# A change to a kernel

A Trainium2 kernel in Tile for eight cores. Each change is traced through the code before it is run; then its result is given, and at the end why.

## The inputs

From the reference program:

~~~python
kernel_name = 'mk_adj_ffn_d1_adj_r2_c0cf47'
_drawn_inputs = setup_float32
def setup_float32(seed: int=0):
    np.random.seed(seed)
    _w = jnp.asarray
    def _rec_inputs():
        import jax
        import jax.numpy as jnp
        _gk = jax.random.key(0)
        x = 7.22e-05 + 1 * jax.random.normal(jax.random.fold_in(_gk, 1), (64, 128, 512), jnp.float32)
        _a = jax.random.bernoulli(jax.random.fold_in(_gk, 2), 0.125, (64, 128, 128))
        _a = jnp.logical_or(_a, jnp.swapaxes(_a, -1, -2))
        _a = jnp.logical_or(_a, jnp.eye(128, dtype=bool))
        _af = _a.astype(jnp.float32)
        _af = _af * jax.random.uniform(jax.random.fold_in(_gk, 3), (64, 128, 128), jnp.float32, 0.05, 4.42607)
        adj = _af
        return (x, adj)
    x, adj = _rec_inputs()
    def _L0_gnn_setup():
        import jax, jax.numpy as jnp
        import numpy as np
        NUM_HEADS = 16
        key = jax.random.key(0)
        ks = jax.random.split(key, 7)
        B, N, D = (16, 256, 512)
        return {'x': jax.random.normal(ks[0], (B, N, D), dtype=jnp.float32), 'spatial_encoding': jax.random.normal(ks[1], (B, N, N), dtype=jnp.float32), 'edge_encoding': jax.random.normal(ks[2], (B, N, N), dtype=jnp.float32), 'Wq': jax.random.normal(ks[3], (D, D), dtype=jnp.float32) * D ** (-0.5), 'Wk': jax.random.normal(ks[4], (D, D), dtype=jnp.float32) * D ** (-0.5), 'Wv': jax.random.normal(ks[5], (D, D), dtype=jnp.float32) * D ** (-0.5), 'Wo': jax.random.normal(ks[6], (D, D), dtype=jnp.float32) * D ** (-0.5)}
    _L0_gnn_all = _L0_gnn_setup()
    _L0_gnn_in = {k: v for k, v in _L0_gnn_all.items() if k in ('Wq', 'Wk', 'Wv', 'Wo')}
    del _L0_gnn_all
    def _L0_ffn_setup():
        import jax, jax.numpy as jnp
        import numpy as np
        B, S, D, E, K = (4, 1024, 512, 8, 2)
        EPS, W_THRES, TEMP = (0.0001, 0.1, 1.0)
        key = jax.random.key(0)
        k1, k2, k3, k4, k5 = jax.random.split(key, 5)
        x = jax.random.normal(k1, (B, S, D), dtype=jnp.float32)
        gate_W = jax.random.normal(k2, (D, E), dtype=jnp.float32) * 0.02
        gate_b = jnp.zeros((E,), dtype=jnp.float32)
        expert_W = jax.random.normal(k3, (E, D, D), dtype=jnp.float32) * 0.02
        expert_b = jnp.zeros((E, D), dtype=jnp.float32)
        return {'x': x, 'gate_W': gate_W, 'gate_b': gate_b, 'expert_W': expert_W, 'expert_b': expert_b}
    _L0_ffn_all = _L0_ffn_setup()
    _L0_ffn_in = {k: v for k, v in _L0_ffn_all.items() if k in ('gate_W', 'gate_b', 'expert_W', 'expert_b')}
    del _L0_ffn_all
    return {'x': x, 'adj': adj, 'L0_gnn_Wq': _L0_gnn_in['Wq'], 'L0_gnn_Wk': _L0_gnn_in['Wk'], 'L0_gnn_Wv': _L0_gnn_in['Wv'], 'L0_gnn_Wo': _L0_gnn_in['Wo'], 'L0_ffn_gate_W': _L0_ffn_in['gate_W'], 'L0_ffn_gate_b': _L0_ffn_in['gate_b'], 'L0_ffn_expert_W': _L0_ffn_in['expert_W'], 'L0_ffn_expert_b': _L0_ffn_in['expert_b']}
def setup_float32(seed=0):
    import zlib
    import numpy as np
    out = dict(_drawn_inputs(seed))
    spreads = {'L0_ffn_gate_b': (0.0, 0.1), 'L0_ffn_expert_b': (0.0, 0.1)}
    factors = {}
    for name, (base, spread) in spreads.items():
        noise = np.random.default_rng([zlib.crc32(name.encode()), seed]).standard_normal(out[name].shape)
        drawn = base * np.exp(spread * noise) if base else spread * noise
        out[name] = jnp.asarray(drawn.astype(out[name].dtype))
    for name, factor in factors.items():
        out[name] = (out[name] * factor).astype(out[name].dtype)
    return out
def setup_inputs():
    return {k: jnp.asarray(v).astype(jnp.bfloat16) for k, v in setup_float32(0).items()}
~~~

## The kernel

This version passes the check below.

~~~python
import numpy as np
import ml_dtypes
from concourse import mybir
import concourse.bass as bass
from concourse.libnrt import (
    PhysicalAddress,
    get_dma_mask_from_physical,
    logical_to_physical_core_id,
)
BF = mybir.dt.bfloat16
F32 = mybir.dt.float32
U32 = mybir.dt.uint32
ALU = mybir.AluOpType
ACT = mybir.ActivationFunctionType
AX = mybir.AxisListType
ENG = mybir.EngineType
NB = 8
GROUPS = ()
CAP = 4
I32 = mybir.dt.int32
EPS = 1e-4
WTH = 0.1
def input_shard_spec():
    m = ("core_a", "core_b", "hbm")
    return {"x": (m, None, None), "adj": (m, None, None)}
def kernel(tc, ins, outs):
    nc = tc.nc
    out = outs[0]
    x, adj = ins["x"], ins["adj"]
    pid_sp = nc.sync.partition_id()
    is0 = pid_sp == 0
    bf = ml_dtypes.bfloat16
    ident_np = np.eye(128, dtype=np.float32).astype(bf)
    sel_np = np.zeros((128, 4, 128), np.float32)
    for i in range(4):
        for g in range(4):
            sel_np[32 * i + g, g, :] = 1.0
    blk_np = np.zeros((128, 32), np.float32)
    for p in range(128):
        blk_np[p, p % 32] = 2.0
    const_np = np.concatenate(
        [ident_np, blk_np.astype(bf), sel_np.reshape(128, 512).astype(bf)], axis=1
    )
    const_d = nc.inline_tensor(const_np)
    tri_np = np.concatenate(
        [np.triu(np.ones((128, 128), np.float32), 1), np.ones((128, 128), np.float32)], axis=1
    ).astype(bf)
    tri_d = nc.inline_tensor(tri_np)
    NTM = 2 * CAP + 7
    tl = np.arange(NTM, dtype=np.float32)
    row = np.concatenate([
        np.tile(128.0 * np.arange(CAP), 8),
        np.repeat(tl, 8),
        128.0 * CAP * np.arange(8),
        tl,
    ]).astype(np.float32)
    cf_d = nc.inline_tensor(np.tile(row, (128, 1)))
    NCF = row.shape[0]
    with (
        tc.tile_pool(name="cst", bufs=1) as cst,
        tc.tile_pool(name="sb", bufs=2) as sb,
        tc.tile_pool(name="small", bufs=2) as sm,
        tc.tile_pool(name="psS", bufs=1, space=bass.MemoryType.PSUM) as psS,
        tc.tile_pool(name="psM", bufs=1, space=bass.MemoryType.PSUM) as psM,
        tc.tile_pool(name="psF", bufs=1, space=bass.MemoryType.PSUM) as psF,
        tc.tile_pool(name="psT", bufs=1, space=bass.MemoryType.PSUM) as psT,
        tc.tile_pool(name="psO", bufs=1, space=bass.MemoryType.PSUM) as psO,
    ):
        const = cst.tile([128, 672], BF, name="const")
        xs = [cst.tile([128, 2, 512], BF, name=f"xs{p}") for p in range(4)]
        adjs = cst.tile([128, NB, 128], BF, name="adjs")
        adjR = [cst.tile([128, 4, 4, 128], BF, name=f"adjR{h}") for h in range(2)]
        adjT = [None] * NB
        wraw = [cst.tile([128, 4, 512], BF, name=f"wraw{i}") for i in range(3)]
        wraw.append(wraw[0])
        wT = [cst.tile([128, 4, 512], BF, name=f"wT{i}") for i in range(4)]
        ew = cst.tile([128, 4, 8 * 512], BF, name="ew")
        tri = cst.tile([128, 256], BF, name="tri")
        cf = cst.tile([128, NCF], F32, name="cf")
        zero = cst.tile([128, 512], BF, name="zero")
        recv = nc.dram_tensor("recv", [NB, 7, 128, 512], BF)
        class Group:
            pass
        groups = []
        for gi, (s0, ns) in enumerate(GROUPS):
            G = Group()
            G.i, G.s0, G.ns, G.nt = gi, s0, ns, 2 * ns + 7
            G.xd = nc.dram_tensor(f"xd{gi}", [8 * CAP * 128, 512], BF)
            G.yd = nc.dram_tensor(f"yd{gi}", [G.nt * 128, 512], BF)
            G.cum = [cst.tile([128, 8], BF, name=f"cum{gi}_{i}") for i in range(ns)]
            G.ohk = cst.tile([128, ns, 2, 8], F32, name=f"ohk{gi}")
            G.posk = cst.tile([128, ns, 2], F32, name=f"posk{gi}")
            G.wk = cst.tile([128, ns, 2], F32, name=f"wk{gi}")
            G.xb = [cst.tile([128, 512], F32, name=f"xb{gi}_{i}") for i in range(ns)]
            G.scat = []
            groups.append(G)
        eb = cst.tile([8, 512], BF, name="eb")
        gw = cst.tile([128, 4, 8], BF, name="gw")
        gb = cst.tile([1, 8], BF, name="gb")
        ones1 = cst.tile([1, 128], BF, name="ones1")
        xnT = [cst.tile([128, 4, 256], BF, name=f"xnT{p}") for p in range(2)] * 2
        QT = [cst.tile([128, 4, 256], BF, name=f"QT{p}") for p in range(3)]
        KT = [cst.tile([128, 4, 256], BF, name=f"KT{p}") for p in range(3)]
        QT.append(QT[0])
        KT.append(KT[0])
        V = [cst.tile([128, 16, 33], BF, name=f"V{b}") for b in range(NB)]
        negm = [cst.tile([128, 4, 32], BF, name=f"negm{i}") for i in range(2)]
        iota8 = cst.tile([128, 8], F32, name="iota8")
        nhalf = cst.tile([128, 2], F32, name="nhalf")
        tph = psT.tile([128, 2, 512], BF, name="tph")
        ob = psO.tile([128, 512], F32, name="ob")
        tn = [0]
        def tp_tile():
            tn[0] += 1
            return tph[:, tn[0] % 2, :]
        ident = const[:, 0:128]
        blk = const[:, 128:160].unsqueeze(1).to_broadcast([128, 4, 32])
        sel = const[:, 160:672].rearrange("p (g m) -> p g m", g=4)
        W = [ins["L0_gnn_Wq"], ins["L0_gnn_Wk"], ins["L0_gnn_Wv"], ins["L0_gnn_Wo"]]
        xr = x.rearrange("(p b) n d -> p n b d", b=2)
        def wload(eng, i):
            eng.dma_start(wraw[i][:], W[i].rearrange("(c p) d -> p c d", p=128))
        nc.gpsimd.memset(zero[:], 0.0)
        nc.sync.dma_start(xs[0][:], xr[0])
        nc.scalar.dma_start(const[:], const_d[:, :])
        wload(nc.sync, 0)
        wload(nc.scalar, 1)
        nc.sync.dma_start(xs[1][:], xr[1])
        nc.sync.dma_start(adjs[:], adj.rearrange("b n m -> n b m"))
        wload(nc.sync, 2)
        nc.sync.dma_start(xs[2][:], xr[2])
        nc.sync.dma_start(xs[3][:], xr[3])
        nc.sync.dma_start(tri[:], tri_d[:, :])
        nc.sync.dma_start(cf[:], cf_d[:, :])
        nc.sync.dma_start(gw[:], ins["L0_ffn_gate_W"].rearrange("(c p) e -> p c e", p=128))
        nc.sync.dma_start(gb[:], ins["L0_ffn_gate_b"].rearrange("(o e) -> o e", o=1))
        nc.sync.dma_start(eb[:], ins["L0_ffn_expert_b"][:, :])
        for e in range(8):
            nc.sync.dma_start(
                ew[:, :, e * 512:(e + 1) * 512],
                ins["L0_ffn_expert_W"][e].rearrange("(c p) f -> p c f", p=128),
            )
        for G in groups:
            for h in range(2):
                nc.sync.dma_start(
                    G.xd[h * 16 * 128:(h + 1) * 16 * 128, :]
                    .rearrange("(c p) d -> p c d", p=128),
                    zero[:].unsqueeze(1).to_broadcast([128, 16, 512]),
                )
        nc.gpsimd.memset(nhalf[:], -0.5)
        for t in negm:
            nc.vector.memset(t[:], 0.0)
        for b in range(NB):
            nc.gpsimd.memset(V[b][:, :, 32:33], 1.0)
        nc.gpsimd.memset(ones1[:], 1.0)
        nc.gpsimd.iota(iota8[:], pattern=[[1, 8]], base=0, channel_multiplier=0,
                       allow_small_or_imprecise_dtypes=True)
        with tc.collective(
            replica_groups=[list(range(8))], shared_outs=[recv[:, :, :, :]], sems=NB
        ) as cc:
            def ln_stats(srcs, tag):
                n = len(srcs)
                mv = sm.tile([128, n, 2], F32, name="mv", tag="mv" + tag)
                rs = sm.tile([128, n], F32, name="rs", tag="rs" + tag)
                for q, src in enumerate(srcs):
                    st = sm.tile([128, 6], F32, name="bnst", tag="bnst" + tag)
                    nc.vector.bn_stats(st[:], src)
                    nc.vector.bn_aggr(mv[:, q, :], st[:])
                nc.gpsimd.tensor_scalar(rs[:], mv[:, :, 1], 1e-5, None, op0=ALU.add)
                nc.gpsimd.tensor_tensor(rs[:], rs[:], nhalf[:, 0:n], op=ALU.pow)
                return mv, rs
            def ln_apply(dst, src, mv, rs, q):
                nc.vector.tensor_scalar(
                    dst, src, mv[:, q, 0:1], rs[:, q:q + 1],
                    op0=ALU.subtract, op1=ALU.mult,
                )
            def transpose4(dst, src, eng=None):
                ps = tp_tile().rearrange("p (k n) -> p k n", k=4)
                for k in range(4):
                    nc.tensor.transpose(ps[:, k, :], src[:, k * 128:(k + 1) * 128], ident)
                nc.scalar.copy(dst, ps)
            wn = [0]
            def wtrans(i):
                for hf in range(2):
                    ps = psS.tile([128, 2, 512], BF, name="wtp", tag=f"S{wn[0] % 4}")
                    for kk in range(2):
                        kd = 2 * hf + kk
                        for c in range(4):
                            nc.tensor.transpose(
                                ps[:, kk, c * 128:(c + 1) * 128],
                                wraw[i][:, c, kd * 128:(kd + 1) * 128], ident,
                            )
                    if wn[0] % 2:
                        nc.vector.tensor_copy(wT[i][:, 2 * hf:2 * hf + 2, :], ps[:])
                    else:
                        nc.scalar.copy(wT[i][:, 2 * hf:2 * hf + 2, :], ps[:])
                    wn[0] += 1
            def ln1(p):
                mv, rs = ln_stats([xs[p][:, q, :] for q in range(2)], "a")
                xns = []
                for q in range(2):
                    xn = sb.tile([128, 512], BF, name="xn", tag="xn")
                    ln_apply(xn[:], xs[p][:, q, :], mv, rs, q)
                    xns.append(xn)
                return [
                    (lambda q=q: transpose4(xnT[p][:, :, q * 128:(q + 1) * 128], xns[q]))
                    for q in range(2)
                ]
            def mm_tile(tag=None):
                if tag is None:
                    return psM.tile([128, 512], F32, name="mm", tag="mm")
                if tag == "ff":
                    return psF.tile([128, 512], F32, name="ff", tag="ff")
                return psS.tile([128, 512], F32, name="mms", tag=tag)
            def proj_qk(p, i, oo, tag="ff", dve=False):
                ps = mm_tile(tag)
                for q in range(2):
                    o = 2 * oo + q
                    for k in range(4):
                        nc.tensor.matmul(
                            ps[:, q * 256:(q + 1) * 256],
                            wT[i][:, k, o * 128:(o + 1) * 128],
                            xnT[p][:, k, :], start=(k == 0), stop=(k == 3),
                        )
                d = (QT, KT)[i][p][:, 2 * oo:2 * oo + 2, :]
                pr = ps[:].rearrange("p (q t) -> p q t", q=2)
                if dve:
                    nc.vector.tensor_scalar(
                        d, pr, 512.0 ** -0.5 if i == 0 else 1.0, None, op0=ALU.mult)
                else:
                    nc.scalar.activation(
                        d, pr, ACT.Copy, scale=512.0 ** -0.5 if i == 0 else 1.0)
            def proj_v(b, tag="ff"):
                ps = mm_tile(tag)
                p, q = divmod(b, 2)
                for k in range(4):
                    nc.tensor.matmul(
                        ps[:], xnT[p][:, k, q * 128:(q + 1) * 128], wT[2][:, k, :],
                        start=(k == 0), stop=(k == 3),
                    )
                nc.scalar.copy(V[b][:, :, 0:32], ps[:].rearrange("p (h d) -> p h d", h=16))
            def proj(p):
                r = []
                for i in range(2):
                    for oo in range(2):
                        r.append(lambda i=i, oo=oo: proj_qk(p, i, oo))
                for q in range(2):
                    r.append(lambda q=q: proj_v(2 * p + q))
                return r
            def adj_t(b, tag="ff"):
                ps = mm_tile(tag)
                for j in range(4):
                    for i in range(4):
                        nc.tensor.matmul(
                            ps[32 * i:32 * i + 32, j * 128:(j + 1) * 128],
                            adjs[:, b, 32 * j:32 * j + 32], ident,
                            start=True, stop=True, tile_position=(0, 32 * i),
                            skip_group_check=True,
                        )
                adjT[b] = sb.tile([128, 4, 128], BF, name="adjT", tag="adjT", bufs=4)
                nc.scalar.copy(adjT[b][:].rearrange("p j n -> p (j n)"), ps[:])
            def adj_r(hf, j, tag="ff"):
                ps = mm_tile(tag)
                for i in range(4):
                    nc.tensor.matmul(
                        ps[32 * i:32 * i + 32, :], ident[:, 32 * j:32 * j + 32],
                        adjs[:, 4 * hf:4 * hf + 4, :].rearrange("p b m -> p (b m)"),
                        start=True, stop=True, tile_position=(0, 32 * i),
                        skip_group_check=True,
                    )
                nc.scalar.copy(adjR[hf][:, j].rearrange("p b m -> p (b m)"), ps[:])
            def score_mm(T, b, bias, lh, rh, nmT=None):
                p, q = divmod(b, 2)
                ts = slice(q * 128, (q + 1) * 128)
                for j in range(4):
                    for i in range(4):
                        r = slice(32 * i, 32 * i + 32)
                        nc.tensor.matmul(
                            T[i][:, :, 32 * j:32 * j + 32], bias[r, j, :], blk[r],
                            start=(j == 0), stop=True, tile_position=(32 * i, 0),
                            skip_group_check=(j > 0),
                        )
                for g in range(4):
                    for i in range(4):
                        r = slice(32 * i, 32 * i + 32)
                        nc.tensor.matmul(
                            T[i][:, g, :], lh[p][r, g, ts], rh[p][r, g, ts],
                            start=False, stop=True, tile_position=(32 * i, 0),
                            skip_group_check=True,
                        )
                if nmT is not None:
                    for g in range(4):
                        for i in range(4):
                            r = slice(32 * i, 32 * i + 32)
                            nc.tensor.matmul(
                                T[i][:, g, :], sel[r, g, :], nmT[r, :],
                                start=False, stop=True, tile_position=(32 * i, 0),
                                skip_group_check=True,
                            )
            def score_tiles(name):
                return [psS.tile([128, 4, 128], F32, name=f"{name}{i}", tag=f"S{i}")
                        for i in range(4)]
            def scores(b):
                S = score_tiles("S")
                score_mm(S, b, adjT[b], QT, KT)
                for i in range(4):
                    nc.vector.tensor_reduce(
                        negm[b % 2][:, i, 0:4], S[i][:], axis=AX.X, op=ALU.max, negate=True
                    )
            def max_t(b):
                ps = tp_tile()[:, 0:128]
                nc.tensor.transpose(
                    ps, negm[b % 2][:].rearrange("p a c -> p (a c)"), ident)
                nmT = sb.tile([128, 128], BF, name="nmT", tag="nmT")
                nc.scalar.copy(nmT[:], ps)
                return nmT
            def scores_t(b, nmT):
                ST = score_tiles("ST")
                score_mm(ST, b, adjR[b // 4][:, :, b % 4, :], KT, QT, nmT)
                PT = []
                for i in range(4):
                    t = sb.tile([128, 4, 128], BF, name="PT", tag=f"PT{i}")
                    nc.scalar.activation(t[:], ST[i][:], ACT.Exp)
                    PT.append(t)
                return PT
            def pv(b, PT, hf, oN):
                nm = negm[b % 2]
                o = (ob if hf == 0 else mm_tile())[:, 0:264].rearrange("p (i g d) -> p i g d", i=2, g=4)
                for ii in range(2):
                    for g in range(4):
                        h = 4 * g + 2 * hf + ii
                        nc.tensor.matmul(
                            o[:, ii, g, :], PT[2 * hf + ii][:, g, :], V[b][:, h, :],
                            start=True, stop=True,
                        )
                rr = sm.tile([128, 2, 4], F32, name="rr", tag="rr")
                mk = sm.tile([128, 2, 4], F32, name="mk", tag="mk")
                nc.vector.reciprocal(rr[:], o[:, :, :, 32])
                nc.vector.scalar_tensor_tensor(
                    mk[:], o[:, :, :, 32], 128.0, nm[:, 2 * hf:2 * hf + 2, 0:4],
                    op0=ALU.not_equal, op1=ALU.logical_or,
                )
                nc.vector.tensor_tensor(rr[:], rr[:], mk[:], op=ALU.mult)
                nc.vector.tensor_tensor(
                    oN[:, :, 2 * hf:2 * hf + 2, :].rearrange("p g i d -> p i g d"),
                    o[:, :, :, 0:32],
                    rr[:].unsqueeze(3).to_broadcast([128, 2, 4, 32]), op=ALU.mult,
                )
            def out_proj(b, oT):
                ps = mm_tile()
                for k in range(4):
                    nc.tensor.matmul(ps[:], oT[:, k, :], wT[3][:, k, :],
                                     start=(k == 0), stop=(k == 3))
                x2 = sb.tile([128, 512], BF, name="x2", tag="x2")
                nc.vector.tensor_tensor(x2[:], ps[:], xs[b // 2][:, b % 2, :], op=ALU.add)
                mv, rs = ln_stats([x2[:]], "b")
                x2n = sb.tile([128, 512], BF, name="x2n", tag="x2n")
                ln_apply(x2n[:], x2[:], mv, rs, 0)
                return x2, x2n
            def gate_mm(x2T):
                gp = ob[:, 264:272]
                nc.tensor.matmul(gp, ones1[:], gb[:], start=True, stop=False)
                for k in range(4):
                    nc.tensor.matmul(gp, x2T[:, k, :], gw[:, k, :],
                                     start=False, stop=(k == 3))
                return gp
            def gate(gp):
                s = sm.tile([128, 8], F32, name="s", tag="s")
                nc.vector.tensor_scalar(s[:], gp, EPS, None, op0=ALU.max)
                t8 = sm.tile([128, 8], F32, name="t8", tag="t8")
                i8 = sm.tile([128, 8], U32, name="i8", tag="i8")
                nc.vector.max(t8[:], s[:])
                d8 = sm.tile([128, 8], F32, name="d8", tag="d8")
                nc.vector.tensor_scalar(d8[:], t8[:], t8[:, 0:1], None, op0=ALU.subtract)
                e8 = sm.tile([128, 8], F32, name="e8", tag="e8")
                es = sm.tile([128, 1], F32, name="es", tag="es")
                nc.scalar.activation(e8[:], d8[:], ACT.Exp, accum_out=es[:])
                nc.vector.max_index(i8[:], t8[:], s[:])
                oh = sm.tile([128, 2, 8], F32, name="oh", tag="oh")
                nc.vector.tensor_tensor(
                    oh[:], iota8[:].unsqueeze(1).to_broadcast([128, 2, 8]),
                    i8[:, 0:2].unsqueeze(2).to_broadcast([128, 2, 8]), op=ALU.is_equal)
                ri = sm.tile([128, 1], F32, name="ri", tag="ri")
                nc.vector.reciprocal(ri[:], es[:])
                w2 = sm.tile([128, 2], F32, name="w2", tag="w2")
                wt = sm.tile([128, 1], F32, name="wt", tag="wt")
                nc.vector.tensor_scalar(w2[:], e8[:, 0:2], ri[:], WTH, op0=ALU.mult, op1=ALU.max)
                nc.vector.scalar_tensor_tensor(
                    wt[:], w2[:, 0:1], w2[:, 1:2], w2[:, 0:1], op0=ALU.add, op1=ALU.bypass)
                rt = sm.tile([128, 1], F32, name="rt", tag="rt")
                nc.vector.reciprocal(rt[:], wt[:])
                nc.vector.tensor_scalar(w2[:], w2[:], rt[:], 0.5, op0=ALU.mult, op1=ALU.mult)
                c1 = sm.tile([128, 8], F32, name="c1", tag="c1")
                cb = sm.tile([128, 8], BF, name="cb", tag="cb")
                nc.vector.tensor_scalar(c1[:], oh[:, 0, :], w2[:, 0:1], None, op0=ALU.mult)
                nc.vector.scalar_tensor_tensor(
                    cb[:], oh[:, 1, :], w2[:, 1:2], c1[:], op0=ALU.mult, op1=ALU.add)
                return cb, oh, w2
            def comb_t(cb):
                ct = tp_tile()[0:8, 0:128]
                nc.tensor.transpose(ct, cb[:], ident)
                cT = sb.tile([8, 128], BF, name="cT", tag="cT")
                nc.scalar.copy(cT[:], ct)
                return cT
            thr = cf[:, 0:8 * CAP].rearrange("p (e t) -> p e t", e=8)
            tcon = cf[:, 8 * CAP:8 * CAP + 8 * NTM].rearrange("p (t e) -> p t e", e=8)
            reg0 = cf[:, 8 * CAP + 8 * NTM:8 * CAP + 8 * NTM + 8]
            tlin = cf[:, 8 * CAP + 8 * NTM + 8:NCF]
            def route(G, bb, oh, w2, x2n, x2, cT):
                b = bb - G.s0
                ohs = sm.tile([128, 8], BF, name="ohs", tag="ohs")
                nc.vector.tensor_tensor(ohs[:], oh[:, 0, :], oh[:, 1, :], op=ALU.add)
                nc.gpsimd.tensor_copy(G.ohk[:, b], oh[:])
                nc.gpsimd.tensor_copy(G.wk[:, b], w2[:])
                pp = ob[:, 272:280]
                nc.tensor.matmul(pp, tri[:, 0:128], ohs[:], start=True, stop=(b == 0))
                if b > 0:
                    nc.tensor.matmul(pp, tri[:, 128:256], G.cum[b - 1][:], start=False, stop=True)
                    nc.gpsimd.tensor_tensor(G.cum[b][:], G.cum[b - 1][:], ohs[:], op=ALU.add)
                else:
                    nc.gpsimd.tensor_copy(G.cum[b][:], ohs[:])
                pf = sm.tile([128, 8], F32, name="pf", tag="pf")
                nc.vector.tensor_tensor(pf[:], pp, reg0, op=ALU.add)
                pm = sm.tile([128, 2, 8], F32, name="pm", tag="pm")
                nc.vector.tensor_tensor(
                    pm[:], oh[:], pf[:].unsqueeze(1).to_broadcast([128, 2, 8]), op=ALU.mult)
                nc.vector.tensor_reduce(G.posk[:, b, :], pm[:], axis=AX.X, op=ALU.add)
                ix = sm.tile([128, 2], U32, name="ix", tag="ix")
                nc.vector.tensor_copy(ix[:], G.posk[:, b, :])
                for j in range(2):
                    i = nc.gpsimd.indirect_dma_start(
                        out=G.xd[:, :],
                        out_offset=bass.IndirectOffsetOnAxis(ap=ix[:, j:j + 1], axis=0),
                        in_=x2n[:], in_offset=None,
                    )
                    for q in G.scat:
                        tc.declare_no_dep(i.ins, q.ins, reason="distinct rows")
                    G.scat.append(i)
                ps = mm_tile()
                nc.tensor.matmul(ps[:], cT[:], eb[:], start=True, stop=True)
                nc.vector.tensor_tensor(G.xb[b][:], ps[:], x2[:], op=ALU.add)
            def tile_map(G):
                tot = ob[:, 280:288]
                nc.tensor.matmul(tot, tri[:, 128:256], G.cum[G.ns - 1][:], start=True, stop=True)
                tt = cst.tile([128, 8], F32, name=f"tt{G.i}")
                nc.vector.tensor_copy(tt[:], tot)
                c1 = cst.tile([128, 8, CAP], F32, name=f"mc1{G.i}")
                nc.vector.tensor_tensor(
                    c1[:], tt[:].unsqueeze(2).to_broadcast([128, 8, CAP]), thr, op=ALU.is_gt)
                nt = cst.tile([128, 8], F32, name=f"nt{G.i}")
                nc.vector.tensor_reduce(nt[:], c1[:], axis=AX.X, op=ALU.add)
                one8 = cst.tile([128, 8], F32, name=f"one8{G.i}")
                nc.vector.memset(one8[:], 1.0)
                end = cst.tile([128, 8], F32, name=f"end{G.i}")
                nc.vector.tensor_tensor_scan(end[:], one8[:], nt[:], 0.0,
                                             op0=ALU.mult, op1=ALU.add)
                le = cst.tile([128, G.nt, 8], F32, name=f"le{G.i}")
                nc.vector.tensor_tensor(
                    le[:], end[:].unsqueeze(1).to_broadcast([128, G.nt, 8]), tcon[:, 0:G.nt], op=ALU.is_le)
                et = cst.tile([128, G.nt], F32, name=f"et{G.i}")
                nc.vector.tensor_reduce(et[:], le[:], axis=AX.X, op=ALU.add)
                nc.vector.tensor_tensor(
                    le[:], le[:], nt[:].unsqueeze(1).to_broadcast([128, G.nt, 8]), op=ALU.mult)
                bt = cst.tile([128, G.nt], F32, name=f"bt{G.i}")
                nc.vector.tensor_reduce(bt[:], le[:], axis=AX.X, op=ALU.add)
                nc.vector.tensor_scalar(et[:], et[:], 7.0, None, op0=ALU.min)
                eo = cst.tile([128, G.nt], I32, name=f"eo{G.i}")
                nc.vector.tensor_scalar(eo[:], et[:], 512.0, None, op0=ALU.mult)
                rw = cst.tile([128, G.nt], F32, name=f"rw{G.i}")
                nc.vector.tensor_tensor(rw[:], tlin[:, 0:G.nt], bt[:], op=ALU.subtract)
                nc.vector.scalar_tensor_tensor(
                    rw[:], et[:], float(CAP), rw[:], op0=ALU.mult, op1=ALU.add)
                ro = cst.tile([128, G.nt], I32, name=f"ro{G.i}")
                nc.vector.tensor_scalar(ro[:], rw[:], 8.0 * CAP - 1, 128.0,
                                        op0=ALU.min, op1=ALU.mult)
                sh = cst.tile([128, 8], F32, name=f"sh{G.i}")
                nc.vector.tensor_tensor(sh[:], end[:], nt[:], op=ALU.subtract)
                nc.vector.scalar_tensor_tensor(
                    sh[:], sh[:], 128.0, reg0, op0=ALU.mult, op1=ALU.subtract)
                pm = cst.tile([128, G.ns * 2, 8], F32, name=f"pmk{G.i}")
                nc.vector.tensor_tensor(
                    pm[:], G.ohk[:].rearrange("p b j e -> p (b j) e"),
                    sh[:].unsqueeze(1).to_broadcast([128, G.ns * 2, 8]), op=ALU.mult)
                yp = cst.tile([128, G.ns * 2], F32, name=f"yp{G.i}")
                nc.vector.tensor_reduce(yp[:], pm[:], axis=AX.X, op=ALU.add)
                yi = cst.tile([128, G.ns * 2], U32, name=f"yi{G.i}")
                nc.vector.tensor_tensor(
                    yi[:], yp[:], G.posk[:].rearrange("p b j -> p (b j)"), op=ALU.add)
                return eo, ro, yi
            def tile_loads(G, ro):
                xg = []
                for t in range(G.nt):
                    r = nc.sync.value_load(ro[0:1, t:t + 1], min_val=0,
                                           max_val=(8 * CAP - 1) * 128)
                    g = sb.tile([128, 512], BF, name="xg", tag="xg", bufs=15)
                    d = nc.sync.dma_start(g[:], G.xd[bass.ds(r, 128), :])
                    for q in G.scat:
                        tc.add_manual_dep(
                            d.ins, q.ins.name,
                            mybir.DependencyInfo(mybir.DependencyClass.Sync,
                                                 mybir.DependencyReason.DATA),
                            reason="rows placed")
                    xg.append(g)
                return xg
            def tile_pieces(G, eo, xg):
                xgT = {}
                def tr(t):
                    xgT[t] = sb.tile([128, 4, 128], BF, name="xgT", tag="xgT", bufs=3)
                    transpose4(xgT[t][:], xg[t])
                def mm(t):
                    ev = nc.tensor.value_load(eo[0:1, t:t + 1], min_val=0, max_val=7 * 512)
                    if t % 2:
                        ps = psF.tile([128, 512], F32, name="ff", tag="ff")
                    else:
                        ps = mm_tile()
                    for k in range(4):
                        nc.tensor.matmul(ps[:], xgT[t][:, k, :], ew[:, k, bass.ds(ev, 512)],
                                         start=(k == 0), stop=(k == 3))
                    y = sb.tile([128, 512], BF, name="y", tag="y", bufs=4)
                    if t % 2:
                        nc.scalar.copy(y[:], ps[:])
                    else:
                        nc.vector.tensor_copy(y[:], ps[:])
                    nc.sync.dma_start(G.yd[t * 128:(t + 1) * 128, :], y[:])
                r = [lambda: tr(0)]
                for t in range(G.nt):
                    if t + 1 < G.nt:
                        r.append(lambda t=t: (tr(t + 1), mm(t)))
                    else:
                        r.append(lambda t=t: mm(t))
                return r
            def collect(G, bb, yi):
                b = bb - G.s0
                g = []
                for j in range(2):
                    t = sb.tile([128, 512], BF, name="yg", tag=f"yg{j}", bufs=3)
                    nc.gpsimd.indirect_dma_start(
                        out=t[:], out_offset=None, in_=G.yd[:, :],
                        in_offset=bass.IndirectOffsetOnAxis(
                            ap=yi[:, 2 * b + j:2 * b + j + 1], axis=0),
                    )
                    g.append(t)
                nc.vector.scalar_tensor_tensor(
                    G.xb[b][:], g[0][:], G.wk[:, b, 0:1], G.xb[b][:], op0=ALU.mult, op1=ALU.add)
                ot = sb.tile([128, 512], BF, name="ot", tag="ot", bufs=4)
                nc.vector.scalar_tensor_tensor(
                    ot[:], g[1][:], G.wk[:, b, 1:2], G.xb[b][:], op0=ALU.mult, op1=ALU.add)
                nc.sync.dma_start(out[bb], ot[:])
                send(bb, ot)
            def comb_scale(cb, x2T):
                xe = []
                for hf in range(2):
                    ps = mm_tile()
                    for q in range(4):
                        e = 4 * hf + q
                        nc.tensor.matmul(
                            ps[:, q * 128:(q + 1) * 128],
                            cb[:, e:e + 1].to_broadcast([128, 128]), ident,
                            start=True, stop=True)
                    cB = sb.tile([128, 4, 128], BF, name="cB", tag="cB")
                    nc.scalar.copy(cB[:].rearrange("p e n -> p (e n)"), ps[:])
                    t = sb.tile([128, 4, 4, 128], BF, name="xe", tag=f"xe{hf}")
                    nc.vector.tensor_tensor(
                        t[:], x2T[:].unsqueeze(1).to_broadcast([128, 4, 4, 128]),
                        cB[:].unsqueeze(2).to_broadcast([128, 4, 4, 128]), op=ALU.mult)
                    xe.append(t)
                return xe
            def ffn(b, x2, cT, xe):
                st = {}
                def piece(e):
                    if e == 0:
                        st["ps"] = psF.tile([128, 512], F32, name="ff", tag="ff")
                        nc.tensor.matmul(st["ps"][:], cT[:], eb[:], start=True, stop=False)
                    ps = st["ps"]
                    for k in range(4):
                        nc.tensor.matmul(
                            ps[:], xe[e // 4][:, e % 4, k, :], ew[:, k, e * 512:(e + 1) * 512],
                            start=False, stop=(e == 7 and k == 3))
                    if e == 7:
                        ot = sb.tile([128, 512], BF, name="ot", tag="ot", bufs=4)
                        nc.vector.tensor_tensor(ot[:], ps[:], x2[:], op=ALU.add)
                        nc.sync.dma_start(out[b], ot[:])
                        send(b, ot)
                return [lambda e=e: piece(e) for e in range(8)]
            def rank0_store(b):
                nc.sync.dma_start(
                    out.rearrange("(r b) n d -> b r n d", r=8)[b, 1:8],
                    recv[b], cond=is0, cond_hint=True,
                )
            def send(b, ot):
                for arm in tc.SwitchCoreId([ENG.Pool], n=256):
                    r = arm.logical % 8
                    base = arm.logical - r
                    node = arm.node_id_4 & 1
                    dst = logical_to_physical_core_id(base, node, trn_type="TRN2")
                    if r == 0:
                        if b > 0:
                            if b == 1:
                                cc.wait_entry_barrier(synchronizes=[recv[:, :, :, :]])
                            tot = 0
                            for q in range(1, 8):
                                src = logical_to_physical_core_id(
                                    base + q, node, trn_type="TRN2")
                                tot += bin(get_dma_mask_from_physical(src, dst)).count("1")
                            cc.wait_inc(cc.sems[b - 1], tot, acquire=[recv[b - 1]])
                    elif b < NB:
                        me = arm.pa.phys
                        pa = PhysicalAddress.from_phys(dst)
                        cc.remote_dma(
                            recv[b, r - 1], ot[:], remote_sem=cc.sems[b],
                            pid=pa.pnc, routing_id=pa.rid,
                            dma_engine_mask=get_dma_mask_from_physical(me, dst),
                        )
                if b > 0:
                    rank0_store(b - 1)
            fill = []
            pre = []
            turn = [0]
            def keep_warm():
                ps = mm_tile("ff")
                for k in range(2):
                    i = nc.tensor.matmul(ps[:], ident, wT[0][:, k, :], start=True, stop=True)
                    tc.keep_in_program_order(i)
            def filler(n):
                for _ in range(n):
                    turn[0] += 1
                    if pre:
                        pre.pop(0)[1]()
                    elif fill:
                        fill.pop(0)()
                    else:
                        keep_warm()
            def need(b):
                while pre and pre[0][0] <= b:
                    pre.pop(0)[1]()
            def add_pre(p, tr):
                e = [lambda: adj_t(2 * p), tr[0], tr[1]] + proj(p)
                e.append(lambda: adj_t(2 * p + 1))
                if p == 0 or p == 2:
                    e += [lambda j=j: adj_r(p // 2, j) for j in range(4)]
                pre.extend((2 * p, f) for f in e)
            tr = ln1(0)
            wtrans(0)
            for f in tr:
                f()
            tr1 = ln1(1)
            proj_qk(0, 0, 0, "S2")
            proj_qk(0, 0, 1, "S3", dve=True)
            wtrans(1)
            proj_qk(0, 1, 0, "S0")
            proj_qk(0, 1, 1, "S1", dve=True)
            adj_t(0, "S2")
            pre += [(1, lambda j=j: adj_r(0, j)) for j in range(4)]
            pre.append((1, lambda: adj_t(1)))
            wload(nc.sync, 3)
            wtrans(2)
            proj_v(0, "S0")
            proj_v(1, "S1")
            add_pre(1, tr1)
            prev = None
            maps = []
            def gate_stage(prev, x2T):
                gp = gate_mm(x2T)
                return gate(gp)
            def finish_gate(prev, x2T, g):
                cb, oh, w2 = g
                b = prev[0]
                cT = comb_t(cb)
                G = next((q for q in groups if q.s0 <= b < q.s0 + q.ns), None)
                if G is not None:
                    route(G, b, oh, w2, prev[2], prev[1], cT)
                    if b == G.s0 + G.ns - 1:
                        eo, ro, yi = tile_map(G)
                        xg = tile_loads(G, ro)
                        fill.extend(tile_pieces(G, eo, xg))
                        fill.extend((lambda q=q: collect(G, q, yi))
                                    for q in range(G.s0, G.s0 + G.ns))
                else:
                    xe = comb_scale(cb, x2T)
                    fill.extend(ffn(b, prev[1], cT, xe))
            scores(0)
            filler(6)
            nmT = max_t(0)
            need(1)
            for b in range(NB):
                PT = scores_t(b, nmT)
                if prev is not None:
                    x2T = sb.tile([128, 4, 128], BF, name="x2T", tag="x2T")
                    transpose4(x2T[:], prev[2])
                filler(2)
                oN = sb.tile([128, 4, 4, 32], BF, name="oN", tag="oN")
                pv(b, PT, 0, oN)
                pv(b, PT, 1, oN)
                if b + 1 < NB:
                    need(b + 1)
                    scores(b + 1)
                if prev is not None:
                    g = gate_stage(prev, x2T)
                filler(2)
                oT = sb.tile([128, 4, 128], BF, name="oT", tag="oT")
                transpose4(oT[:], oN[:].rearrange("p g i d -> p (g i d)"))
                if b == 0:
                    wtrans(3)
                filler(1)
                x2, x2n = out_proj(b, oT)
                filler(2)
                if b + 1 < NB:
                    nmT = max_t(b + 1)
                if prev is not None:
                    finish_gate(prev, x2T, g)
                if b in (0, 2):
                    p = b // 2 + 2
                    tr = ln1(p)
                    add_pre(p, tr)
                filler(2)
                prev = (b, x2, x2n)
            x2T = sb.tile([128, 4, 128], BF, name="x2T", tag="x2T")
            transpose4(x2T[:], prev[2])
            g = gate_stage(prev, x2T)
            finish_gate(prev, x2T, g)
            filler(len(fill))
            send(NB, None)
~~~

## The check

Each version is built for the chip and then run in the instruction-level simulator with its race detector on. The run must end, and the outputs must be finite and agree with the reference within bounds. A version can fail by a data race, a semaphore race, a deadlock, NaN or inf, wrong values, a read of memory that it has not written, or a refusal by the build. The simulator fills memory that was never written with NaN and refuses most reads of bytes that still belong to an earlier tile. Tile gives a tile its slot at its first write; tiles of one tag take their slots in the order in which the code first writes them, while other ready work may be reordered; a deadlock over slots is found when the kernel is built. The race detector takes semaphore waits and drains, with what follows from them, as order. Queue order serves between TensorE's matmuls and transposes, except in the row-tile case below; on another engine it does not order a compute instruction's write after an earlier compute instruction's read, whatever the distance. It also counts as data races, when nothing orders them, two engines on one PSUM bank and 32-partition quadrant, reads included; two matmuls from different row tiles of one tiling mode into one bank and quadrant; and two Pool instructions in which different Q7 cores both read or both write the same 16 partitions, the cores being counted from each operand's start partition. A wait on an engine's compute instruction covers its earlier compute instructions. Most reads of SBUF or PSUM bytes last written under another tensor's name are refused, padding included.

## Change 1, to the kernel above

~~~diff
--- before.py
+++ after.py
@@ -212,7 +212,7 @@
                 if tag == "ff":
                     return psF.tile([128, 512], F32, name="ff", tag="ff")
                 return psS.tile([128, 512], F32, name="mms", tag=tag)
-            def proj_qk(p, i, oo, tag="ff", dve=False):
+            def proj_qk(p, i, oo, tag=None, dve=False):
                 ps = mm_tile(tag)
                 for q in range(2):
                     o = 2 * oo + q
@@ -230,7 +230,7 @@
                 else:
                     nc.scalar.activation(
                         d, pr, ACT.Copy, scale=512.0 ** -0.5 if i == 0 else 1.0)
-            def proj_v(b, tag="ff"):
+            def proj_v(b, tag=None):
                 ps = mm_tile(tag)
                 p, q = divmod(b, 2)
                 for k in range(4):
@@ -247,7 +247,7 @@
                 for q in range(2):
                     r.append(lambda q=q: proj_v(2 * p + q))
                 return r
-            def adj_t(b, tag="ff"):
+            def adj_t(b, tag=None):
                 ps = mm_tile(tag)
                 for j in range(4):
                     for i in range(4):
@@ -259,7 +259,7 @@
                         )
                 adjT[b] = sb.tile([128, 4, 128], BF, name="adjT", tag="adjT", bufs=4)
                 nc.scalar.copy(adjT[b][:].rearrange("p j n -> p (j n)"), ps[:])
-            def adj_r(hf, j, tag="ff"):
+            def adj_r(hf, j, tag=None):
                 ps = mm_tile(tag)
                 for i in range(4):
                     nc.tensor.matmul(
@@ -325,7 +325,7 @@
                 return PT
             def pv(b, PT, hf, oN):
                 nm = negm[b % 2]
-                o = (ob if hf == 0 else mm_tile())[:, 0:264].rearrange("p (i g d) -> p i g d", i=2, g=4)
+                o = ob[:, 0:264].rearrange("p (i g d) -> p i g d", i=2, g=4)
                 for ii in range(2):
                     for g in range(4):
                         h = 4 * g + 2 * hf + ii
@@ -351,7 +351,7 @@
                 for k in range(4):
                     nc.tensor.matmul(ps[:], oT[:, k, :], wT[3][:, k, :],
                                      start=(k == 0), stop=(k == 3))
-                x2 = sb.tile([128, 512], BF, name="x2", tag="x2")
+                x2 = sb.tile([128, 512], BF, name="x2", tag="x2", bufs=4)
                 nc.vector.tensor_tensor(x2[:], ps[:], xs[b // 2][:, b % 2, :], op=ALU.add)
                 mv, rs = ln_stats([x2[:]], "b")
                 x2n = sb.tile([128, 512], BF, name="x2n", tag="x2n")
@@ -399,7 +399,7 @@
             def comb_t(cb):
                 ct = tp_tile()[0:8, 0:128]
                 nc.tensor.transpose(ct, cb[:], ident)
-                cT = sb.tile([8, 128], BF, name="cT", tag="cT")
+                cT = sb.tile([8, 128], BF, name="cT", tag="cT", bufs=4)
                 nc.scalar.copy(cT[:], ct)
                 return cT
             thr = cf[:, 0:8 * CAP].rearrange("p (e t) -> p e t", e=8)
@@ -616,20 +616,13 @@
             fill = []
             pre = []
             turn = [0]
-            def keep_warm():
-                ps = mm_tile("ff")
-                for k in range(2):
-                    i = nc.tensor.matmul(ps[:], ident, wT[0][:, k, :], start=True, stop=True)
-                    tc.keep_in_program_order(i)
             def filler(n):
                 for _ in range(n):
                     turn[0] += 1
-                    if pre:
+                    if pre and (turn[0] % 2 or not fill):
                         pre.pop(0)[1]()
                     elif fill:
                         fill.pop(0)()
-                    else:
-                        keep_warm()
             def need(b):
                 while pre and pre[0][0] <= b:
                     pre.pop(0)[1]()
@@ -678,45 +671,57 @@
                 else:
                     xe = comb_scale(cb, x2T)
                     fill.extend(ffn(b, prev[1], cT, xe))
-            scores(0)
-            filler(6)
-            nmT = max_t(0)
-            need(1)
-            for b in range(NB):
-                PT = scores_t(b, nmT)
-                if prev is not None:
-                    x2T = sb.tile([128, 4, 128], BF, name="x2T", tag="x2T")
-                    transpose4(x2T[:], prev[2])
+            def slots():
+                base = [1, 1, 2, 1, 2, 2]
+                extra = (len(pre) + 1) // 2
+                for q in range(extra):
+                    base[(2, 4, 5, 0, 1, 3)[q % 6]] += 1
+                return base
+            with tc.manual_schedule(engines={ENG.PE}):
+                scores(0)
+                filler(6)
+                nmT = max_t(0)
+                need(1)
+                for b in range(NB):
+                    sl = slots()
+                    PT = scores_t(b, nmT)
+                    if prev is not None:
+                        x2T = sb.tile([128, 4, 128], BF, name="x2T", tag="x2T")
+                        transpose4(x2T[:], prev[2])
+                    filler(sl[0])
+                    oN = sb.tile([128, 4, 4, 32], BF, name="oN", tag="oN")
+                    pv(b, PT, 0, oN)
+                    if prev is not None:
+                        g = gate_stage(prev, x2T)
+                    filler(sl[1])
+                    pv(b, PT, 1, oN)
+                    if b + 1 < NB:
+                        need(b + 1)
+                        scores(b + 1)
+                    filler(sl[2])
+                    oT = sb.tile([128, 4, 128], BF, name="oT", tag="oT")
+                    transpose4(oT[:], oN[:].rearrange("p g i d -> p (g i d)"))
+                    if prev is not None:
+                        finish_gate(prev, x2T, g)
+                    if b == 0:
+                        wtrans(3)
+                    filler(sl[3])
+                    x2, x2n = out_proj(b, oT)
+                    if b in (0, 2):
+                        p = b // 2 + 2
+                        tr = ln1(p)
+                        add_pre(p, tr)
+                    filler(sl[4])
+                    if b + 1 < NB:
+                        nmT = max_t(b + 1)
+                    filler(sl[5])
+                    prev = (b, x2, x2n)
+                x2T = sb.tile([128, 4, 128], BF, name="x2T", tag="x2T")
                 filler(2)
-                oN = sb.tile([128, 4, 4, 32], BF, name="oN", tag="oN")
-                pv(b, PT, 0, oN)
-                pv(b, PT, 1, oN)
-                if b + 1 < NB:
-                    need(b + 1)
-                    scores(b + 1)
-                if prev is not None:
-                    g = gate_stage(prev, x2T)
-                filler(2)
-                oT = sb.tile([128, 4, 128], BF, name="oT", tag="oT")
-                transpose4(oT[:], oN[:].rearrange("p g i d -> p (g i d)"))
-                if b == 0:
-                    wtrans(3)
+                transpose4(x2T[:], prev[2])
                 filler(1)
-                x2, x2n = out_proj(b, oT)
-                filler(2)
-                if b + 1 < NB:
-                    nmT = max_t(b + 1)
-                if prev is not None:
-                    finish_gate(prev, x2T, g)
-                if b in (0, 2):
-                    p = b // 2 + 2
-                    tr = ln1(p)
-                    add_pre(p, tr)
-                filler(2)
-                prev = (b, x2, x2n)
-            x2T = sb.tile([128, 4, 128], BF, name="x2T", tag="x2T")
-            transpose4(x2T[:], prev[2])
-            g = gate_stage(prev, x2T)
-            finish_gate(prev, x2T, g)
-            filler(len(fill))
+                g = gate_stage(prev, x2T)
+                filler(4)
+                finish_gate(prev, x2T, g)
+                filler(len(fill))
             send(NB, None)
~~~

### Trace

1. Hunks in order.
   - `proj_qk`, `proj_v`, `adj_t`, `adj_r`: default tag changes from "ff" (psF, one buffer) to None, which is `psM` tag "mm" (one buffer).
   - `pv`: both halves now use `ob[:, 0:264]`; before, half 1 took an mm tile.
   - `x2` gets `bufs=4`, and so does `cT`.
   - `keep_warm` is removed; `filler` takes `pre` on odd turns, or whenever `fill` is empty, and `fill` otherwise.
   - The main loop moves into `tc.manual_schedule(engines={ENG.PE})`, with slot counts from `slots()`. `gate_stage` goes between the `pv` halves, `finish_gate` before `out_proj`, `add_pre` before filler 4, `max_t` after filler 4.

2. PSUM and SBUF space. psS has four tags S0..S3, and psM, psF, psT, psO one each: eight banks, none added. SBUF grows by 2 × 1024 B (x2) and 2 × 256 B (cT). The total is roughly 160 KiB against about 208 KiB, so it fits.

3. If PE follows program order, can the single "ff" buffer block? `ffn` opens it at `e == 0` and releases it only after the add at `e == 7`. With the old default, an `adj_t` popped between two pieces would need psF before piece 7 and stop PE for ever. The new defaults remove every such user: with `GROUPS = ()` only `ffn` is left on "ff". Two batches' pieces do not interleave, since `fill` is popped from the front. Closed by `tag=None`.

4. Can "mm" block? Its users are `proj_*`, `adj_*`, `out_proj` and `comb_scale`. Each writes its matmuls together and reads them out in the same function, so no mm tile is open over another's first write. A read-out can still stall if its destination has no slot: `adjT` (4), `x2` (4), `cB` (2, which in turn depends on `xe0`/`xe1`, 2 each). If an `xe` slot were freed only by a PE instruction placed later, PE could be stuck. The fill backlog has to be counted.

5. Trips before the loop and at b=0. `pre` holds 4 `adj_r`, `adj_t(1)` and 10 from `add_pre(1)`: 15. `filler(6)` leaves 9 at turn 6, with all `adj_r(0, j)`, `adj_t(1)` and `adj_t(2)` done. At b=0 `extra = 5`, so slots are [2,2,3,1,3,3]. Fillers 0 to 3 take 8, leaving `adj_t(3)`; `add_pre(2)` adds 14; fillers 4 and 5 take 6. `pre` = 9, turn 20.

6. b=1: slots [2,2,3,1,3,3]. The first 7 pops leave pre 2, turn 27. `finish_gate` for batch 0 gives fill 8. Turn 28 takes fill (7); 29 to 31 give pre 0, fill 6; 32 to 34 leave fill 3.
   b=2: slots [1,1,2,1,2,2]. Fill reaches 0 before `finish_gate` for batch 1 (8). Filler 3 leaves 7; `add_pre(3)` adds 10; turns 40 to 43 leave fill 5, pre 8.
   b=3: slots [2,1,3,1,3,3]. Turns 44 to 49 leave fill 2, pre 5. `finish_gate` for batch 2 makes 10; turns 50 to 56 leave fill 6, pre 2.

7. b=4: slots [1,1,3,1,2,2]. Before `finish_gate` fill is 3, pre 0; then 11, ending at 6. b=5: 6 to 2, plus 8, ends at 5. b=6: 5 to 1, plus 8, ends at 4. b=7: 4 to 0, plus 8, ends at 3. The tail `filler(2)` and `filler(1)` take those 3; `filler(4)` finds nothing; `finish_gate` adds 8 and `filler(len(fill))` takes all 8. Every piece is issued, so all eight outputs and sends occur.

8. Apply that to slots. `xe` of batch n needs batch n-2's pieces done. At batch 2, two pieces of batch 1 remain and batch 0 is done; at batch 3 only batch 2 has pieces left; at batch 4 only batch 3. The first write of each `xe` therefore depends only on earlier PE work, and `cB` is released with it. `x2` of batch n lives until piece 7 in trip n+2 at the latest: at most three or four live tiles, for example 1, 2, 3 around b=3, against 4 buffers. `cT` lives shorter. No slot cycle.

9. `adjT`, four buffers. `adj_t(4)` and `adj_t(5)` come after `add_pre(2)` at b=0, after `scores(0)` and `scores(1)`. `adj_t(6)` and `adj_t(7)` come after `add_pre(3)` at b=2, after `scores(2)` and `scores(3)`. Readers precede reuse. `xn` (2): `ln1(2)` needs `ln1(1)`'s transposes, popped first at b=0; `ln1(3)` needs `ln1(2)`'s, popped at the end of b=0.

10. Are aliases overwritten too early? `xnT[2]` is `xnT[0]`, whose `proj(0)` reads were issued before the loop. `xnT[3]` is `xnT[1]`, with `proj(1)` all done at b=0. `QT[3]`/`KT[3]` are index 0, rewritten from b=3, while their last readers are `scores_t(1)` at b=1. `scores(4)` at b=3 needs `proj(2)`, done in b=1, and `adjR[1]`, whose last `adj_r` falls at turn 31. `scores(6)` at b=5 needs `proj(3)`, done by turn 59. No read precedes its write.

11. `ob` now carries half 0, the gate at columns 264:272, and half 1. Does `start=True` of `gate_mm` destroy half 0 sums? The Trainium skill's PSUM page says such a matmul clears bits over the bank, not data, and half 0's matmuls are single-shot. Conversely, could half 1's `start=True` cut the gate sum? The five gate matmuls are contiguous in `gate_mm`, and in PE order no `pv` matmul falls among them. Values stand.

12. Bank conflicts on `ob`: vector reads half 0 and `gp` while PE next writes the bank. It is one tensor, and Tile serialises a same-bank pair of two engines within a tensor, so half 1 waits for `nc.vector.tensor_scalar(s[:], gp, ...)` and the half 0 reads. This costs time only. `adj_t`/`adj_r` in psM write quadrants 32i with `tile_position=(0, 32 * i)`: column tiles, full rows, no row-tile clash.

13. psS with order fixed: `scores_t(b)` fills S0..S3 after the reduce; the exps release them before `scores(b+1)`; `wtrans(3)` has `wn` 6 and 7, hence S2 and S3, after `scores(1)` and before `scores_t(1)`. Its readers are copies into `wT[3]`, before `out_proj(0)`. `negm[b % 2]` is read by both `pv(b)` halves before `scores(b+2)` rewrites it.

14. Semaphores: `send` runs in batch order from piece 7, and `send(NB, None)` is still last. `cc.sems[b]`, the barrier at b==1 and the stores are untouched. Removing `keep_warm` removes only throwaway matmuls. How `manual_schedule` treats the Pool core switches inside it is not printed; it names PE only.

15. Forecast: a pass. The riskiest access is the first write of a reused slot under fixed PE order, chiefly `xe`/`cB` behind mm; the backlog count of steps 6 to 8 closes it, and `tag=None` keeps psF for `ffn` alone. The remaining doubt is the builder's unseen scheduling mode.

Verdict before the run: it passes the check (chance of passing: 88 in 100).

### Result

The version passed the check.

## Why change 1 passed

A near version deadlocked:

~~~text
concourse.bass_interp.DeadlockException: Deadlock detected!
Tile mm_1865 (needed by I-1866, InstMatmult from kernel.py::220) is waiting for a slot of tag 'mm' (without tag= or offset=, a tile's tag is its name) of pool 'psM' (bufs=1); all of that tag's slots are held by mm_1849.
Tile x2_1854 (needed by I-1855, InstTensorTensor from kernel.py::355) is waiting for a slot of tag 'x2' (without tag= or offset=, a tile's tag is its name) of pool 'sb' (bufs=2); all of that tag's slots are held by x2_1069, x2_1555.
If the tiles on a line above must be live at the same time, raise bufs= for their tag or give some of them another tag.
[cut]
~~~

From that version to this one:

~~~diff
--- before.py
+++ after.py
@@ -352,5 +352,5 @@
                     nc.tensor.matmul(ps[:], oT[:, k, :], wT[3][:, k, :],
                                      start=(k == 0), stop=(k == 3))
-                x2 = sb.tile([128, 512], BF, name="x2", tag="x2")
+                x2 = sb.tile([128, 512], BF, name="x2", tag="x2", bufs=4)
                 nc.vector.tensor_tensor(x2[:], ps[:], xs[b // 2][:, b % 2, :], op=ALU.add)
                 mv, rs = ln_stats([x2[:]], "b")
@@ -400,5 +400,5 @@
                 ct = tp_tile()[0:8, 0:128]
                 nc.tensor.transpose(ct, cb[:], ident)
-                cT = sb.tile([8, 128], BF, name="cT", tag="cT")
+                cT = sb.tile([8, 128], BF, name="cT", tag="cT", bufs=4)
                 nc.scalar.copy(cT[:], ct)
                 return cT
~~~

The most fragile place is `out_proj`, which opens the single `mm` slot and frees it only when the add into `x2` runs. An `x2` tile lives until its batch's `piece(7)` reads it, and `manual_schedule` holds PE to code order.

In trip 3, `finish_gate` for batch 2 finds two pieces of batch 1 left. Turn 50 takes one, so `piece(7)` of batch 1 is still queued when `out_proj(3)` runs. The `x2` tiles of batches 1 and 2 are alive and a third is needed. Turn 51 is odd and takes `proj_qk` from `pre`, which needs `mm`; `piece(7)` comes only at turn 52.

With two buffers this is a cycle. The message shows it: `x2_1854` finds both slots held, `mm_1849` (likely `out_proj(3)`'s tile) keeps the only `mm` slot, and `mm_1865`, a matmul, waits for it. With `bufs=4` the third tile gets a slot, the add frees `mm`, and PE goes on. By this recount three `x2` tiles are the maximum.

The deciding rule, from the message and the code: a slot is refilled only when its holder's readers can run. The `cT` hunk is likely not needed: `cT` is read only at `e == 0`, and the message names no `cT`. Either line alone is not run.

On a chip. No chip run of this version is shown, and a pass in the simulator leaves that open.

The trace in hindsight. The forecast was right. Step 8 decided it: `x2` tiles 1, 2, 3 live around b=3 against 4 buffers, resting on the backlog of steps 6 and 7, whose turns recount correctly.

Step 8 is loose in "three or four live tiles": the count never exceeds three. Step 15 is false in "chiefly `xe`/`cB` behind mm": the tight slot was `x2`, since at each `xe` reuse batch n-2 had no pieces left, while at `out_proj(3)` batch 1 still had one. Step 10 is false where `scores(4)` at b=3 needs `adjR[1]`: `scores` reads `adjT[4]`, written at turn 16, and `adjR[1]` is first read by `scores_t(4)` at b=4, so its conclusion stands.

Step 14 leaves the builder's handling of Pool switches under `manual_schedule` unseen, and step 15 its scheduling mode; the pass settles both for this build. Step 3's stop with the old tag is not run.

To carry over. When a change fixes PE program order and interleaves queued pieces, count for each tag how many tiles are live when a one-buffer PSUM tile waits for its read-out's destination, and check that the release does not wait on a PE instruction placed after the next user of that PSUM tag.
